# A change to a kernel

A Trainium2 kernel in raw Bass. Each change is traced through the code before it is run; then its result is given, and at the end why.

## The inputs

From the reference program:

~~~python
kernel_name = 'mk_macaron_d2_jaxref_r8_5d2359'
~~~

The reference program's inputs, by name, type and shape:

~~~text
L0_attn_hidden_states: float32 [4, 1024, 128]
L0_attn_W_in: float32 [512, 128]
L0_attn_conv_w1: float32 [256, 4]
L0_attn_conv_b1: float32 [256]
L0_attn_conv_w2: float32 [256, 4]
L0_attn_conv_b2: float32 [256]
L0_attn_conv_gates: float32 [2]
L0_attn_W_x: float32 [96, 256]
L0_attn_W_dt: float32 [256, 64]
L0_attn_b_dt: float32 [256]
L0_attn_A_log: float32 [256, 16]
L0_attn_D_param: float32 [256]
L0_attn_W_out: float32 [128, 256]
L0_ffn_W_r: float32 [128, 128]
L0_ffn_W_k: float32 [128, 128]
L0_ffn_W_v: float32 [128, 128]
L0_ffn_mu_r: float32 [128]
L0_ffn_mu_k: float32 [128]
L1_attn_gamma: float32 [128]
L1_attn_w_qkv: float32 [3072, 128]
L1_attn_w_out: float32 [128, 1024]
L1_ffn_router_w: float32 [8, 128]
L1_ffn_w1: float32 [8, 512, 128]
L1_ffn_b1: float32 [8, 512]
L1_ffn_w2: float32 [8, 128, 512]
L1_ffn_b2: float32 [8, 128]
~~~

## The kernel

This version passes the check below. Parts that the changes do not touch are left out, as marked.

~~~python
from contextlib import ExitStack
import numpy as np
# ... lines 3 to 8 stand in the diff
ALU = mybir.AluOpType
ACT = mybir.ActivationFunctionType
AX = mybir.AxisListType
P = 128
B, L, D = 4, 1024, 128
NT = B * L // P
TB = L // P
CH = 512
HALVES = L // CH
HALO = 6
LN_EPS = 1e-5
NB = 2
NS = 16
R = 64
BC = 2 * NS
KW = 4
H, DH = 8, 128
E, F = 8, 512
FC = F // P
MT = 72
XSLOTS = 8
YSLOTS = 4
assert MT % XSLOTS == 0 and MT >= 2 * NT + E - 1
class Scope:
    def __init__(self, nc, tag):
        self.nc, self.tag, self.stack, self.sems = nc, tag, ExitStack(), []
    def __enter__(self):
        return self
    def __exit__(self, *e):
        self.stack.__exit__(*e)
        if e[0] is None and self.sems:
            self.nc.clear_and_free_semaphores(self.sems)
            self.nc.all_engine_barrier()
    def sb(self, name, shape, dt=F32):
        return self.stack.enter_context(self.nc.sbuf_tensor(f"{self.tag}_{name}", shape, dt))
    def ps(self, name, shape, dt=F32):
        return self.stack.enter_context(self.nc.psum_tensor(f"{self.tag}_{name}", shape, dt))
    def sem(self, name):
        handle = self.nc.alloc_semaphore(f"{self.tag}_{name}")
        self.sems.append(handle)
        return handle
    def block(self):
        return self.stack.enter_context(self.nc.Block())
def load_phase(nc, g, A):
    with Scope(nc, "load") as s:
# ... lines 54 to 57 left out
        block = s.block()
        @block.sync
        def _(sp):
# ... lines 61 to 66 left out
        def _(act):
            for dst, name in g.weights:
                act.dma_start(dst, A[name]).then_inc(g.loaded, 16)
        @block.gpsimd
        def _(pool):
            pool.memset(g.ident[:, :], 0.0).then_inc(ident_zero, 1)
# ... lines 73 to 76 left out
        def _(dve):
            dve.memset(g.xnT[:, :, 0:HALO], 0.0).then_inc(halo_zero, 1)
def layernorm_phase(nc, g, tag, keep_tokens=False, rms_gamma=None):
    with Scope(nc, tag) as s:
# ... lines 81 to 91 left out
        waited = s.sem("waited")
# ... lines 93 to 99 left out
        block = s.block()
        @block.vector
        def _(dve):
# ... lines 103 to 106 left out
            dve.wait_ge(stats_done, B)
            dve.tensor_tensor(diff, stats[:, :, 1], stats[:, :, 4], ALU.subtract).then_inc(chain, 1)
            dve.tensor_tensor(total, stats[:, :, 1], stats[:, :, 4], ALU.add).then_inc(chain, 1)
            dve.tensor_tensor(m2, stats[:, :, 2], stats[:, :, 5], ALU.add).then_inc(chain, 1)
            dve.wait_ge(chain, 3)
            dve.tensor_tensor(diff, diff, diff, ALU.mult).then_inc(chain, 1)
            dve.tensor_scalar(mean, total, 0.5, None, ALU.mult).then_inc(chain, 1)
            dve.tensor_scalar(m2, m2, 1.0 / D, LN_EPS, ALU.mult, ALU.add).then_inc(chain, 1)
# ... lines 115 to 118 left out
            dve.reciprocal(rstd, std).then_inc(chain, 1)
            dve.wait_ge(chain, 7)
            if rms_gamma is not None:
# ... lines 122 to 124 left out
                dve.tensor_scalar(lengths, lengths, 1e-12, float(D) ** -0.5, ALU.max, ALU.mult).then_inc(chain, 1)
                dve.wait_ge(chain, 8)
                dve.reciprocal(total, lengths).then_inc(chain, 1)
                dve.wait_ge(chain, 9)
                dve.tensor_tensor(rstd, rstd, total, ALU.mult).then_inc(chain, 1)
# ... lines 130 to 141 left out
        def _(pe):
# ... lines 143 to 149 left out
        def _(act):
            act.sem_inc(psT_free, HALVES)
            act.wait_ge(var_ready, 1)
            act.activation(std, var, ACT.Sqrt).then_inc(std_ready, 1)
            if rms_gamma is not None:
                act.wait_ge(shift_ready, 1)
                with act.Fori(0, B) as b:
                    act.wait_ge(lengths_ready, b)
                    act.sem_inc(waited, 1)
                    for j in range(TB):
                        t = bass.ds(b * TB + j, 1)
                        last = act.activation(square[:, j, :], g.x[:, b * TB + j, :], ACT.Square,
                                              bias=shift[:, t], scale=rstd[:, t], accum_out=lengths[:, t])
                    last.then_inc(lengths_ready, 1)
                act.wait_ge(lengths_ready, B)
                act.activation(lengths, lengths, ACT.Sqrt).then_inc(roots_ready, 1)
            with act.Fori(0, B) as b:
                for h in range(HALVES):
                    act.wait_ge(transposed, HALVES * b + h + 1)
                    act.sem_inc(waited, 1)
                    out = g.xnT[:, b, HALO + h * CH:HALO + (h + 1) * CH]
                    if rms_gamma is None:
                        act.activation(out, psT[:, h, :], ACT.Copy).then_inc(psT_free, 1)
                    else:
                        act.activation(out, psT[:, h, :], ACT.Identity, scale=rms_gamma).then_inc(psT_free, 1)
        if keep_tokens:
            @block.sync
            def _(sp):
                for h in range(HALVES):
                    sp.sem_inc(rows_kept[h], 16)
# ... lines 180 to 184 left out
                for h in range(HALVES):
                    sp.wait_ge(rows_kept[h], 16 * (B + 1))
def ffn_phase(nc, g, tag):
    with Scope(nc, tag) as s:
# ... lines 189 to 198 left out
        ps_t = s.ps("ps_t", [P, HALVES, CH])
        consts = s.sem("consts")
        waited = s.sem("waited")
# ... lines 202 to 208 left out
        v_ready = s.sem("v_ready")
        prod_ready = s.sem("prod_ready")
        back = s.sem("back")
        added = s.sem("added")
        block = s.block()
        @block.scalar
        def _(act):
            act.wait_ge(g.loaded, g.LOADED)
            with act.Fori(0, B) as b:
                for h in range(HALVES):
                    for k in range(2):
                        act.wait_ge(mix_ready, 4 * b + 2 * h + k + 1)
                        act.sem_inc(waited, 1)
                        act.activation(part[:, k, :], g.xnT[:, b, HALO + h * CH:HALO + (h + 1) * CH], ACT.Identity,
                                       scale=mu[:, k:k + 1]).then_inc(part_ready, 1)
# ... lines 224 to 231 left out
        def _(pe):
            pe.wait_ge(g.loaded, g.LOADED)
            with pe.Fori(0, B) as b:
                for h in range(HALVES):
                    pe.wait_ge(added, HALVES * b)
# ... lines 237 to 240 left out
                for h in range(HALVES):
                    pe.wait_ge(square_ready, HALVES * b + h + 1)
                    pe.matmul(ps_v[:, h, :], w[:, 2, :], relu[:, h, :], start=True, stop=True).then_inc(v_ready, 1)
# ... lines 244 to 249 left out
        def _(dve):
            dve.wait_ge(g.loaded, g.LOADED)
            dve.tensor_scalar(one_minus[:, :], mu[:, :], -1.0, 1.0, ALU.mult, ALU.add).then_inc(consts, 1)
            dve.wait_ge(consts, 1)
            dve.sem_inc(mix_ready, 2)
            with dve.Fori(0, B) as b:
                for h in range(HALVES):
                    for k in range(2):
                        dve.wait_ge(part_ready, 4 * b + 2 * h + k + 1)
                        lo = HALO - 1 + h * CH
                        dve.scalar_tensor_tensor(out=mixed[:, h, k, :], in0=g.xnT[:, b, lo:lo + CH],
                                                 scalar=one_minus[:, k:k + 1], in1=part[:, k, :],
                                                 op0=ALU.mult, op1=ALU.add).then_inc(mix_ready, 1)
                for h in range(HALVES):
                    dve.wait_ge(gate_ready, HALVES * b + h + 1)
                    dve.wait_ge(v_ready, HALVES * b + h + 1)
                    dve.tensor_tensor(prod[:, h, :], gate[:, h, :], ps_v[:, h, :], ALU.mult).then_inc(prod_ready, 1)
                for h in range(HALVES):
                    dve.wait_ge(back, HALVES * b + h + 1)
                    x = g.x[:, bass.ds(b * TB + h * 4, 4), :]
                    dve.scalar_tensor_tensor(out=x, in0=ps_t[:, h, :].rearrange("p (j c) -> p j c", j=4), scalar=0.5,
                                             in1=x, op0=ALU.mult, op1=ALU.add).then_inc(added, 1)
def mamba_phase(nc, g, A):
    with Scope(nc, "mamba") as s:
# ... lines 274 to 302 left out
        bank = s.ps("bank", [P, 8, CH])
# ... lines 304 to 321 left out
        v_ready = s.sem("v_ready")
# ... lines 323 to 338 left out
        y_ready = s.sem("y_ready")
        projected = s.sem("projected")
        added = s.sem("added")
        block = s.block()
# ... lines 343 to 347 left out
        def _(pool):
            pool.memset(xin[:, :, 0:HALO], 0.0).then_inc(pick_steps, 1)
# ... lines 350 to 355 left out
            pool.sem_inc(read_ready, 4)
# ... lines 357 to 371 left out
        def _(act):
            act.wait_ge(g.loaded, g.LOADED)
            act.activation(gates[:, :], g.gates[:, :], ACT.Exp, accum_out=gsum[:, :]).then_inc(gate_exp, 1)
            act.activation(neg_a[:, :, :], g.a_log[:, :, :], ACT.Exp).then_inc(gate_exp, 1)
            with act.Fori(0, B) as b:
                for h in range(HALVES):
# ... lines 378 to 381 left out
                    for blk in range(NB):
                        for k in range(2):
                            act.wait_ge(conv_ready, 8 * b + 4 * h + 2 * blk + k + 1)
                            act.wait_ge(xc_ready, HALVES * b + h)
                            act.activation((silu1, silu2)[k][:, blk, :], bank[:, 2 + 2 * blk + k, :], ACT.Silu,
                                           bias=g.conv_b[:, blk, k:k + 1]).then_inc(silu_ready, 1)
                    for blk in range(NB):
                        act.wait_ge(z_ready, 4 * b + NB * h + blk + 1)
                        act.wait_ge(y_ready, NB * b)
                        act.activation(zs[:, blk, cols(h)], bank[:, 6 + blk, :], ACT.Silu).then_inc(zs_ready, 1)
                    act.wait_ge(low_ready, HALVES * b + h + 1)
                    act.activation(low[:, :], bank[0:R, 0, :], ACT.Copy).then_inc(low_copied, 1)
                    act.activation(bc_hi[:, :], bank[0:3 * BC, 1, :], ACT.Copy).then_inc(bc_split, 1)
                    act.activation(bc[0:BC, cols(h)], bank[0:BC, 1, :], ACT.Copy).then_inc(bc_split, 1)
                    act.wait_ge(bc_rest_ready, HALVES * b + h + 1)
                    act.activation(bc_mid[2 * BC:3 * BC, :], bc_rest[2 * BC:3 * BC, :], ACT.Copy).then_inc(bc_split, 1)
                    act.activation(bc[BC:2 * BC, cols(h)], bc_rest[BC:2 * BC, :], ACT.Copy).then_inc(bc_split, 1)
                    for blk in range(NB):
                        act.wait_ge(dt_ready, 4 * b + NB * h + blk + 1)
                        act.activation(v[:, blk, :], bank[:, 2 + blk, :], ACT.Identity, bias=g.b_dt[:, blk:blk + 1])\
                            .then_inc(v_ready, 1)
                    act.wait_ge(v_ready, 4 * b + NB * h + NB)
# ... lines 404 to 406 left out
                    act.activation(ex[:, :, :], mag[:, :, :], ACT.Exp, scale=-1.0).then_inc(ex_ready, 1)
                    act.wait_ge(ex_ready, HALVES * b + h + 1)
                    act.activation(ln[:, :, :], ex[:, :, :], ACT.Ln, bias=1.0).then_inc(ln_ready, 1)
# ... lines 410 to 421 left out
        def _(dve):
            dve.wait_ge(gate_exp, 2)
            dve.reciprocal(gsum[:, :], gsum[:, :]).then_inc(consts, 1)
            dve.tensor_scalar(g.neg_a[:, :, :], neg_a[:, :, :], -1.0, None, ALU.mult).then_inc(consts_done, 1)
# ... lines 426 to 430 left out
            dve.tensor_scalar(gates[:, :], gates[:, :], gsum[:, :], None, ALU.mult).then_inc(consts, 1)
            dve.wait_ge(consts, 2)
            dve.sem_inc(scanned, NB)
            with dve.Fori(0, B) as b:
                for h in range(HALVES):
# ... lines 436 to 440 left out
                    dve.scalar_tensor_tensor(out=xc[:, :, cols(h)], in0=silu2[:, :, :], scalar=gates[:, 1:2],
                                             in1=xc[:, :, cols(h)], op0=ALU.mult, op1=ALU.add).then_inc(xc_ready, 1)
                    dve.wait_ge(bc_split, 8 * b + 4 * h + 1)
                    dve.tensor_tensor(bc_rest[BC:2 * BC, :], bank[BC:2 * BC, 1, :], bc_hi[BC:2 * BC, :], ALU.subtract)
                    dve.tensor_tensor(bc_rest[2 * BC:3 * BC, :], bank[2 * BC:3 * BC, 1, :], bc_hi[2 * BC:3 * BC, :],
                                      ALU.subtract).then_inc(bc_rest_ready, 1)
                    dve.wait_ge(bc_split, 8 * b + 4 * h + 4)
                    dve.tensor_tensor(bc[2 * BC:3 * BC, cols(h)], bc_rest[2 * BC:3 * BC, :], bc_mid[2 * BC:3 * BC, :],
                                      ALU.subtract).then_inc(bc_ready, 1)
# ... lines 450 to 465 left out
                for n in range(NS):
                    for blk in range(NB):
                        dve.wait_ge(b_spread, NS * b + n + 1)
                        dve.wait_ge(scanned, NB * NS * b + NB * n + blk + 1)
                        dve.tensor_tensor(drive[:, blk, :], u[:, blk, :],
                                          bank[:, 0:2, :].rearrange("p k t -> p (k t)"), ALU.mult).then_inc(driven, 1)
                    for blk in range(NB):
# ... lines 473 to 476 left out
                        dve.tensor_tensor_scan(state[:, blk, :], decay[:, blk, :], drive[:, blk, :], 0.0,
                                               ALU.mult, ALU.add).then_inc(scanned, 1)
                for blk in range(NB):
                    dve.wait_ge(summed, NB * NS * b + NB * NS + NB)
                    dve.wait_ge(projected, b)
                    dve.scalar_tensor_tensor(out=y[:, blk, :], in0=xc[:, blk, :], scalar=g.d_param[:, blk:blk + 1],
                                             in1=bank[:, 4 + 2 * blk:6 + 2 * blk, :].rearrange("p k t -> p (k t)"),
                                             op0=ALU.mult, op1=ALU.add).then_inc(y_part, 1)
                for blk in range(NB):
                    dve.wait_ge(y_part, NB * b + blk + 1)
                    dve.wait_ge(zs_ready, 4 * b + 4)
                    dve.tensor_tensor(y[:, blk, :], y[:, blk, :], zs[:, blk, :], ALU.mult).then_inc(y_ready, 1)
                dve.wait_ge(projected, b + 1)
                xb = g.x[:, bass.ds(b * TB, TB), :]
                dve.tensor_tensor(xb, xb, bank[:, 0:2, :].rearrange("p k (j c) -> p (k j) c", c=D), ALU.add)\
                    .then_inc(added, 1)
        @block.tensor
        def _(pe):
            pe.wait_ge(consts_done, 1 + NB * 2 * KW)
            pe.wait_ge(pick_steps, 5)
            pe.sem_inc(summed, NB)
            with pe.Fori(0, B) as b:
                for h in range(HALVES):
                    pe.wait_ge(added, b)
# ... lines 501 to 509 left out
                    pe.wait_ge(v_ready, 4 * b + NB * h)
                    pe.wait_ge(silu_ready, 8 * b + 4 * h)
                    pe.wait_ge(c_copied, NS * b)
                    for blk in range(NB):
                        pe.wait_ge(x_copied, 2 * NB * b + NB * h + blk + 1)
                        for k in range(2):
                            for tap in range(KW):
                                at = HALO + h * CH - (k + 1) * (KW - 1 - tap)
# ... lines 518 to 535 left out
                pe.wait_ge(v_ready, 4 * b + 4)
# ... lines 537 to 556 left out
                pe.wait_ge(y_ready, NB * b + NB)
# ... lines 558 to 563 left out
        def _(sp):
            sp.wait_ge(added, B)
def load_experts_phase(nc, g, A):
    with Scope(nc, "fetch") as s:
        block = s.block()
        @block.sync
        def _(sp):
            for dst, name in g.late_weights:
                sp.dma_start(dst, A[name]).then_inc(g.late_loaded, 16)
def moe_route_phase(nc, g, tag):
    with Scope(nc, tag) as s:
# ... lines 575 to 579 left out
        first, second, both = field("first"), field("second"), field("both")
# ... lines 581 to 585 left out
        before = s.sb("before", [P, P], BF16)
# ... lines 587 to 622 left out
        block = s.block()
# ... lines 624 to 628 left out
        def _(pool):
# ... lines 630 to 641 left out
            pool.memset(before[:, :], 1.0).then_inc(before_zero, 1)
# ... lines 643 to 646 left out
        def _(pe):
            pe.wait_ge(g.late_loaded, g.LATE_LOADED)
            for t in range(NT):
                lo = HALO + (t % TB) * P
# ... lines 651 to 658 left out
            for T in range(2 * NT):
                if T % GROUP == 0:
                    pe.wait_ge(lists_ready, T // GROUP + 1)
# ... lines 662 to 665 left out
        def _(act):
            act.wait_ge(shifted, 1)
            act.activation(score[:, :, :], prob[:, :, :], ACT.Exp).then_inc(exp_ready, 1)
        @block.vector
        def _(dve):
# ... lines 671 to 678 left out
            dve.tensor_tensor(prob[:, :, :], logits, spread(top), ALU.subtract).then_inc(shifted, 1)
# ... lines 680 to 699 left out
            dve.tensor_tensor(g.weight[:, 0, :], p1[:, :], denom[:, :], ALU.mult).then_inc(rows_ready, 1)
            dve.tensor_tensor(g.weight[:, 1, :], p2[:, :], denom[:, :], ALU.mult).then_inc(rows_ready, 1)
# ... lines 702 to 747 left out
            dve.tensor_scalar(none[:, :], found[:, :], 0.0, float(4 * B * L), ALU.is_lt, ALU.mult).then_inc(chain, 1)
# ... lines 749 to 751 left out
            dve.tensor_tensor(found[:, :], found[:, :], none[:, :], ALU.add).then_inc(chain, 1)
# ... lines 753 to 757 left out
def moe_expert_phase(nc, g, tag):
    with Scope(nc, tag) as s:
        xs = s.sb("xs", [P, XSLOTS, D])
# ... lines 761 to 766 left out
        ps_t = s.ps("ps_t", [P, 2, CH])
# ... lines 768 to 776 left out
        y_ready = s.sem("y_ready")
        y_out = [s.sem(f"y_out{k}") for k in range(YSLOTS)]
        block = s.block()
# ... lines 780 to 790 left out
        def _(pool):
# ... lines 792 to 800 left out
            for n in range(MT):
                if n + XSLOTS - 2 < MT:
                    gather(n + XSLOTS - 2)
                pool.wait_ge(y_ready, n + 1)
# ... lines 805 to 811 left out
        def _(pe):
            def step(n, r, known):
                if on(known, 0):
# ... lines 815 to 818 left out
                    pe.transpose(ps_x[:, r % 2, 0:P], xs[:, k, :], g.ident[:, :]).then_inc(x_turned, 1)
# ... lines 820 to 833 left out
                if on(known, 3):
# ... lines 835 to 837 left out
                    pe.wait_ge(y_ready, n - 3 + 1 - 2 if known is None else max(known - 4, 0))
# ... lines 839 to 844 left out
        def _(act):
            act.sem_inc(xT_ready, 2)
            act.sem_inc(hT_ready, 2)
            def step(n, r, known):
                if on(known, 0):
# ... lines 850 to 852 left out
                    act.activation(xT[:, r % 2, :], ps_x[:, r % 2, 0:P], ACT.Copy).then_inc(xT_ready, 1)
# ... lines 854 to 861 left out
        def _(dve):
            dve.sem_inc(pre_ready, 2)
            def step(n, r, known):
# ... lines 865 to 872 left out
                if on(known, 3):
# ... lines 874 to 881 left out
                    dve.tensor_tensor(ys[:, k, :], ps_y[:, m_of(r), 0:D], g.b2[:, bass.ds(e * D, D)], ALU.add)\
                        .then_inc(y_ready, 1)
# ... lines 884 to 886 left out
def moe_combine_phase(nc, g, tag):
    with Scope(nc, tag) as s:
        GROUP = 4
        rows = s.sb("rows", [P, 2, NT, D])
        fetched = [s.sem(f"fetched{q}") for q in range(NT // GROUP)]
        half_added = s.sem("half_added")
        block = s.block()
        @block.sync
        def _(sp):
            src = g.expert_rows.rearrange("(k t p) c -> p k t c", p=P, t=NT)
            for q in range(NT // GROUP):
                some = slice(q * GROUP, (q + 1) * GROUP)
                for k in range(2):
                    sp.dma_start(rows[:, k, some, :], src[:, k, some, :]).then_inc(fetched[q], 16)
        @block.vector
        def _(dve):
            for q in range(NT // GROUP):
                dve.wait_ge(fetched[q], 16 * 2)
                for k in range(2):
                    for t in range(q * GROUP, (q + 1) * GROUP):
                        if k == 1:
                            dve.wait_ge(half_added, t + 1)
                        last = dve.scalar_tensor_tensor(out=g.x[:, t, :], in0=rows[:, k, t, :],
                                                        scalar=g.weight[:, k, t:t + 1], in1=g.x[:, t, :],
                                                        op0=ALU.mult, op1=ALU.add)
# ... lines 912 to 963 stand in the diff
            pool.memset(causal[:, :], 0.0).then_inc(mask_steps, 1)
            pool.wait_ge(mask_steps, 2)
            pool.affine_select(out=ident16[:, :], in_=ident16[:, :], compare_op=ALU.not_equal, fill=1.0,
# ... lines 967 to 1111 stand in the diff
        block = s.block()
        @block.sync
        def _(sp):
            view = out.rearrange("b (n p) c -> p (b n) c", p=P)
            for q in range(4):
                n = NT // 4
                sp.dma_start(view[:, q * n:(q + 1) * n, :], g.x[:, q * n:(q + 1) * n, :]).then_inc(stored, 16)
            sp.wait_ge(stored, 64)
class Shared:
    pass
STAGES = 6
SKIP = 0
def program(nc, A, out):
    _ = 0
    with ExitStack() as stack:
        g = Shared()
        g.x = stack.enter_context(nc.sbuf_tensor("x", [P, NT, D], F32))
        g.xnT = stack.enter_context(nc.sbuf_tensor("xnT", [P, B, HALO + L], F32))
        g.ident = stack.enter_context(nc.sbuf_tensor("ident", [P, P], F32))
        g.w_ffn = stack.enter_context(nc.sbuf_tensor("w_ffn", [P, 3, D], F32))
        g.mu = stack.enter_context(nc.sbuf_tensor("mu", [P, 2], F32))
        g.w_in = stack.enter_context(nc.sbuf_tensor("w_in", [P, 2 * NB * P], F32))
        g.w_x = stack.enter_context(nc.sbuf_tensor("w_x", [P, NB, R + 3 * BC], F32))
        g.w_dt = stack.enter_context(nc.sbuf_tensor("w_dt", [R, NB * P], F32))
        g.w_out = stack.enter_context(nc.sbuf_tensor("w_out", [P, NB, D], F32))
        g.conv_w = stack.enter_context(nc.sbuf_tensor("conv_w", [P, NB, 2 * KW], F32))
        g.conv_b = stack.enter_context(nc.sbuf_tensor("conv_b", [P, NB, 2], F32))
        g.b_dt = stack.enter_context(nc.sbuf_tensor("b_dt", [P, NB], F32))
        g.d_param = stack.enter_context(nc.sbuf_tensor("d_param", [P, NB], F32))
        g.a_log = stack.enter_context(nc.sbuf_tensor("a_log", [P, NB, NS], F32))
        g.neg_a = stack.enter_context(nc.sbuf_tensor("neg_a", [P, NB, NS], F32))
        g.gates = stack.enter_context(nc.sbuf_tensor("gates", [P, 2], F32))
# ... lines 1144 to 1147 left out
        g.loaded = stack.enter_context(nc.semaphore("loaded"))
        g.LOADED = 16 * len(g.weights)
        g.token_rows = nc.dram_tensor("token_rows", (B * L, D), F32, kind="Internal").ap()
        g.expert_rows = nc.dram_tensor("expert_rows", (2 * B * L, D), F32, kind="Internal").ap()
        load_phase(nc, g, A)
        if STAGES >= 1:
            layernorm_phase(nc, g, "ln0")
            ffn_phase(nc, g, "ffn0")
        if STAGES >= 2 and not SKIP:
            layernorm_phase(nc, g, "ln1")
            mamba_phase(nc, g, A)
        if STAGES >= 3:
            layernorm_phase(nc, g, "ln2")
            g.w1 = stack.enter_context(nc.sbuf_tensor("w1", [P, E * F], F32))
            g.w2 = stack.enter_context(nc.sbuf_tensor("w2", [P, E * F], F32))
            g.b1 = stack.enter_context(nc.sbuf_tensor("b1", [P, E * F], F32))
            g.b2 = stack.enter_context(nc.sbuf_tensor("b2", [P, E * D], F32))
            g.router = stack.enter_context(nc.sbuf_tensor("router", [P, E], F32))
            g.source = stack.enter_context(nc.sbuf_tensor("source", [P, MT], U32))
# ... lines 1167 to 1178 stand in the diff
            ffn_phase(nc, g, "ffn1")
        if STAGES >= 4:
            layernorm_phase(nc, g, "ln3", keep_tokens=True)
            moe_route_phase(nc, g, "route0")
            moe_expert_phase(nc, g, "experts0")
            moe_combine_phase(nc, g, "combine0")
        if STAGES >= 5:
            layernorm_phase(nc, g, "ln4", rms_gamma=g.gamma[:, 0:1])
            attention_phase(nc, g, A)
        if STAGES >= 6:
            layernorm_phase(nc, g, "ln5", keep_tokens=True)
            moe_route_phase(nc, g, "route1")
            moe_expert_phase(nc, g, "experts1")
            moe_combine_phase(nc, g, "combine1")
        store_phase(nc, g, out)
def laid_out(i):
    def t(a):
        return np.ascontiguousarray(np.asarray(a).T)
    def blocks(a):
        a = np.asarray(a)
        return np.ascontiguousarray(a.reshape(NB, P, -1).transpose(1, 0, 2))
    w_x = np.asarray(i["L0_attn_W_x"]).T
    return {
        "hidden": np.ascontiguousarray(np.asarray(i["L0_attn_hidden_states"]).reshape(B * L, D)),
        "w_ffn": np.stack([t(i["L0_ffn_W_r"]), t(i["L0_ffn_W_k"]), t(i["L0_ffn_W_v"])], axis=1),
        "mu": np.stack([np.asarray(i["L0_ffn_mu_r"]), np.asarray(i["L0_ffn_mu_k"])], axis=1),
        "w_in": t(i["L0_attn_W_in"]),
        "w_x": blocks(np.concatenate([w_x[:, :R]] + 3 * [w_x[:, R:]], axis=1)),
        "w_dt": t(i["L0_attn_W_dt"]),
        "w_out": blocks(t(i["L0_attn_W_out"])),
        "conv_w": blocks(np.concatenate([i["L0_attn_conv_w1"], i["L0_attn_conv_w2"]], axis=1)),
        "conv_b": blocks(np.stack([i["L0_attn_conv_b1"], i["L0_attn_conv_b2"]], axis=1)),
        "b_dt": blocks(i["L0_attn_b_dt"])[:, :, 0],
        "d_param": blocks(i["L0_attn_D_param"])[:, :, 0],
        "a_log": blocks(i["L0_attn_A_log"]),
        "w1": np.asarray(i["L1_ffn_w1"]).transpose(2, 0, 1).reshape(P, E * F),
# ... lines 1215 to 1221 stand in the diff
        "gates": np.broadcast_to(np.asarray(i["L0_attn_conv_gates"])[None], (P, 2)),
    }
def kernel(**inputs):
    import concourse.bacc as bacc
    from concourse.bass_utils import run_bass_kernel_spmd
    nc = bacc.Bacc("TRN2", target_bir_lowering=False, num_devices=1)
    arrays, aps = {}, {}
    for name, a in laid_out(inputs).items():
        a = np.ascontiguousarray(a)
        arrays[f"in_{name}"] = a
        aps[name] = nc.dram_tensor(f"in_{name}", a.shape, mybir.dt.from_np(a.dtype), kind="ExternalInput").ap()
    out = nc.dram_tensor("out_x", (B, L, D), F32, kind="ExternalOutput").ap()
    program(nc, aps, out)
    r = run_bass_kernel_spmd(nc, [arrays], core_ids=[0])
    return r.results[0]["out_x"]
~~~

## The check

Each version is built for the chip and then run in the instruction-level simulator with its race detector on. The run must end, and the outputs must be finite and agree with the reference within bounds. A version can fail by a data race, a semaphore race, a deadlock, NaN or inf, wrong values, a read of memory that it has not written, or a refusal by the build. The simulator fills memory that was never written with NaN and refuses most reads of bytes that still belong to an earlier tile. The race detector takes semaphore waits and drains, with what follows from them, as order. Queue order serves between TensorE's matmuls and transposes, except in the row-tile case below; on another engine it does not order a compute instruction's write after an earlier compute instruction's read, whatever the distance. It also counts as data races, when nothing orders them, two engines on one PSUM bank and 32-partition quadrant, reads included; two matmuls from different row tiles of one tiling mode into one bank and quadrant; and two Pool instructions in which different Q7 cores both read or both write the same 16 partitions, the cores being counted from each operand's start partition. A wait on an engine's compute instruction covers its earlier compute instructions. Most reads of SBUF or PSUM bytes last written under another tensor's name are refused, padding included.

## Change 1, to the kernel above

~~~diff
--- before.py
+++ after.py
@@ -3,6 +3,7 @@
 import concourse.bass as bass
 from concourse import mybir
 F32 = mybir.dt.float32
+F32R = mybir.dt.float32r
 BF16 = mybir.dt.bfloat16
 I32 = mybir.dt.int32
 U32 = mybir.dt.uint32
@@ -912,52 +913,62 @@
                         if k == 0:
                             last.then_inc(half_added, 1)
 def attention_phase(nc, g, A):
-    order = [("Q", 0), ("T", 0), ("S", 2), ("Q", 1), ("T", 1), ("S", 3), ("Q", 2), ("T", 2), ("S", 4), ("Q", 3),
-             ("T", 3), ("S", 5), ("PV", 0), ("T", 4), ("S", 6), ("PR", 0), ("T", 5), ("S", 7), ("Q", 4), ("T", 6),
-             ("Q", 5), ("T", 7), ("S", TB), ("PV", 1), ("S", TB + 1), ("PR", 1)]
-    parts = [[(lo, min(lo + 4, i + 1)) for lo in range(0, i + 1, 4)] for i in range(TB)]
-    upto = [sum(len(p) for p in parts[:i + 1]) for i in range(TB)]
-    NQ, NG = 6, TB // 4
-    with Scope(nc, "attn") as s:
-        xs = s.sb("xs", [P, L])
-        w = s.sb("w", [P, 2, 3 * DH])
-        q = s.sb("q", [P, 2, L])
-        k = s.sb("k", [P, 2, L])
-        v = s.sb("v", [P, 2, TB * DH])
-        probs = s.sb("probs", [P, 2, L])
-        pT = [s.sb(f"pT{G}", [P, 4 * (G + 1), CH]) for G in range(NG)]
-        oT = s.sb("oT", [P, NG, CH])
-        neg_max = s.sb("neg_max", [P, 2])
-        row_sum = s.sb("row_sum", [P, 2, TB])
-        inv_sum = s.sb("inv_sum", [P, NG, 4])
-        ident16 = s.sb("ident16", [P, P], BF16)
-        causal = s.sb("causal", [P, P], BF16)
-        ps_s = s.ps("ps_s", [P, 2, L])
-        ps_t = s.ps("ps_t", [P, 2, CH])
-        ps_q = s.ps("ps_q", [P, CH])
-        ps_o = s.ps("ps_o", [P, CH])
-        mask_steps = s.sem("mask_steps")
-        x_staged = s.sem("x_staged")
-        w_staged = s.sem("w_staged")
-        waited = s.sem("waited")
-        proj_ready = s.sem("proj_ready")
-        proj_copied = s.sem("proj_copied")
-        scores_ready = s.sem("scores_ready")
-        max_ready = s.sem("max_ready")
-        probs_ready = s.sem("probs_ready")
-        turned = s.sem("turned")
-        pT_copied = s.sem("pT_copied")
-        pv_ready = s.sem("pv_ready")
-        oT_copied = s.sem("oT_copied")
-        out_ready = s.sem("out_ready")
-        inv_ready = s.sem("inv_ready")
-        added = s.sem("added")
-        block = s.block()
-        def heads(eng, run):
-            with eng.Fori(0, B) as b:
-                with eng.Fori(0, H // 2) as pair:
-                    for slot in range(2):
-                        run(b * H + pair * 2 + slot, b, pair * 2 + slot, slot)
+    STEPS = 2 * TB
+    PAIRS = H // 2
+    projections = {1: ("y", 1, 0), 3: ("y", 1, 1), 5: ("v", 0, 0), 7: ("v", 0, 1),
+                   9: ("y", 2, 0), 11: ("y", 2, 1), 13: ("v", 0, 2), 15: ("v", 0, 3)}
+    number = {s: n for n, s in enumerate(sorted(projections))}
+    FIRST = 6
+    V_CHUNKS = 4
+    parts = [[(lo, min(lo + 4, s % TB + 1)) for lo in range(0, s % TB + 1, 4)] for s in range(STEPS)]
+    upto = [sum(len(p) for p in parts[:s + 1]) for s in range(STEPS)]
+    UNITS = upto[-1]
+    PASSES = ((0, 0), (0, 1), (1, 0))
+    with Scope(nc, "attn") as s_:
+        xk = s_.sb("xk", [P, 2, 2, L], F32R)
+        xs = s_.sb("xs", [P, 2, L], F32R)
+        m_all = s_.sb("m_all", [P, 2, H * D], F32R)
+        n_all = s_.sb("n_all", [P, 2, H * D], F32R)
+        m = s_.sb("m", [P, 2, 2, D], F32R)
+        y = s_.sb("y", [P, 2, 2, L], F32R)
+        v = s_.sb("v", [P, 2, TB, 2 * D])
+        probs = s_.sb("probs", [P, 2, L])
+        pT = s_.sb("pT", [P, 2, L])
+        neg_max = s_.sb("neg_max", [P, 2])
+        row_sum = s_.sb("row_sum", [P, 4])
+        inv_sum = s_.sb("inv_sum", [P, 2])
+        ident16 = s_.sb("ident16", [P, P], BF16)
+        causal = s_.sb("causal", [P, P], BF16)
+        ps_s = s_.ps("ps_s", [P, 2, L])
+        ps_t = s_.ps("ps_t", [P, 2, CH])
+        ps_p = s_.ps("ps_p", [P, CH])
+        ps_o = s_.ps("ps_o", [P, CH])
+        mask_steps = s_.sem("mask_steps")
+        folded = s_.sem("folded")
+        fold_hi = s_.sem("fold_hi")
+        fold_lo = s_.sem("fold_lo")
+        x_hi = s_.sem("x_hi")
+        x_lo = s_.sem("x_lo")
+        x_staged = s_.sem("x_staged")
+        m_staged = s_.sem("m_staged")
+        waited = s_.sem("waited")
+        y_ready = s_.sem("y_ready")
+        y_hi = s_.sem("y_hi")
+        y_lo = s_.sem("y_lo")
+        v_ready = s_.sem("v_ready")
+        v_copied = s_.sem("v_copied")
+        proj_taken = s_.sem("proj_taken")
+        scores_ready = s_.sem("scores_ready")
+        max_ready = s_.sem("max_ready")
+        probs_ready = s_.sem("probs_ready")
+        turned = s_.sem("turned")
+        pT_copied = s_.sem("pT_copied")
+        pv_ready = s_.sem("pv_ready")
+        inv_ready = s_.sem("inv_ready")
+        added = s_.sem("added")
+        block = s_.block()
+        def sequence(G):
+            return 0 if isinstance(G, int) else (G // PAIRS) % B
         @block.gpsimd
         def _(pool):
             pool.memset(ident16[:, :], 0.0).then_inc(mask_steps, 1)
@@ -967,145 +978,204 @@
                                base=0, pattern=[[-1, P]], channel_multiplier=1).then_inc(mask_steps, 1)
             pool.affine_select(out=causal[:, :], in_=causal[:, :], compare_op=ALU.is_ge, fill=-1e30,
                                base=0, pattern=[[-1, P]], channel_multiplier=1).then_inc(mask_steps, 1)
-            def stage_w(it, h, slot):
-                pool.wait_ge(proj_ready, NQ * it)
+            def stage_x(b, slot):
+                x = g.xnT[:, b, HALO:HALO + L]
+                pool.wait_ge(v_ready, V_CHUNKS * PAIRS * b + 1)
                 pool.sem_inc(waited, 1)
-                pool.tensor_copy(w[:, slot, :], g.w_qkv[:, bass.ds(h * 3 * DH, 3 * DH)]).then_inc(w_staged, 1)
+                pool.tensor_copy(xk[:, slot, 0, :], x).then_inc(x_hi, 1)
+                pool.wait_ge(x_hi, b + 1)
+                pool.sem_inc(waited, 1)
+                pool.tensor_tensor(xk[:, slot, 1, :], x, xk[:, slot, 0, :].bitcast(F32), ALU.subtract)\
+                    .then_inc(x_lo, 1)
+                pool.wait_ge(x_lo, b + 1)
+                pool.sem_inc(waited, 1)
+                pool.tensor_copy(xs[:, :, :], xk[:, slot, :, :]).then_inc(x_staged, 1)
+            def stage_m(head, h, slot):
+                pool.wait_ge(y_ready, 2 * head + 2)
+                pool.sem_inc(waited, 1)
+                pool.tensor_copy(m[:, slot, :, :], m_all[:, :, bass.ds(h * D, D)]).then_inc(m_staged, 1)
             with pool.Fori(0, B) as b:
-                pool.wait_ge(proj_ready, NQ * H * b + NQ)
-                pool.sem_inc(waited, 1)
-                pool.tensor_copy(xs[:, :], g.xnT[:, b, HALO:HALO + L]).then_inc(x_staged, 1)
-                with pool.Fori(0, H // 2) as pair:
+                stage_x(b, b % 2)
+                pool.wait_ge(fold_lo, 1)
+                with pool.Fori(0, PAIRS) as pair:
                     for slot in range(2):
-                        stage_w(b * H + pair * 2 + slot, pair * 2 + slot, slot)
-            stage_w(B * H, 0, 0)
-        def project(eng, it, c, slot):
-            eng.wait_ge(proj_copied, NQ * it + c)
-            if c == 0:
-                eng.wait_ge(w_staged, it + 1)
-            if c < 4:
-                last = eng.matmul(ps_q[:, :], w[:, slot, (c // 2) * DH:(c // 2 + 1) * DH],
-                                  xs[:, (c % 2) * CH:(c % 2 + 1) * CH], start=True, stop=True)
-            else:
-                for j in range(4):
-                    t = (c - 4) * 4 + j
-                    last = eng.matmul(ps_q[:, j * DH:(j + 1) * DH], xs[:, t * P:(t + 1) * P],
-                                      w[:, slot, 2 * DH:3 * DH], start=True, stop=True)
-            last.then_inc(proj_ready, 1)
-        def scores(eng, it, i, slot):
-            eng.wait_ge(proj_copied, NQ * it + 4)
-            eng.wait_ge(probs_ready, TB * it + i + 1)
-            n = (i + 1) * P
-            for lo in range(0, n, CH):
-                hi = min(lo + CH, n)
-                last = eng.matmul(ps_s[:, i % 2, lo:hi], q[:, slot, i * P:(i + 1) * P], k[:, slot, lo:hi],
-                                  start=True, stop=(hi < n))
-            last = eng.matmul(ps_s[:, i % 2, i * P:n], ident16[:, :], causal[:, :], start=False, stop=True)
-            last.then_inc(scores_ready, 1)
+                        stage_m(b * H + pair * 2 + slot, pair * 2 + slot, slot)
+            stage_m(B * H, 0, 0)
         @block.tensor
         def _(pe):
-            pe.sem_inc(proj_ready, NQ)
+            def project_y(G, c, n, head, slot):
+                pe.wait_ge(proj_taken, n + 1)
+                pe.wait_ge(m_staged, head + 1)
+                b = sequence(G)
+                for k, (one, two) in enumerate(PASSES):
+                    last = pe.matmul(ps_p[:, :], m[:, slot, one, :], xk[:, b % 2, two, c * CH:(c + 1) * CH],
+                                     start=(k == 0), stop=(k == 2))
+                last.then_inc(y_ready, 1)
+            def project_v(G, c, n):
+                pe.wait_ge(proj_taken, n + 1)
+                pe.wait_ge(x_staged, sequence(G) + 1)
+                pair = 0 if isinstance(G, int) else G % PAIRS
+                for j in range(2):
+                    t = 2 * c + j
+                    for k, (one, two) in enumerate(PASSES):
+                        last = pe.matmul(ps_p[:, j * 2 * D:(j + 1) * 2 * D], xs[:, one, t * P:(t + 1) * P],
+                                         n_all[:, two, bass.ds(pair * 2 * D, 2 * D)], start=(k == 0), stop=(k == 2))
+                last.then_inc(v_ready, 1)
+            def scores(G, s, head, slot):
+                i = s % TB
+                t = G * STEPS + s
+                pe.wait_ge(y_lo, 2 * head + i // 4 + 1)
+                pe.wait_ge(probs_ready, t + 1)
+                b = sequence(G)
+                n = (i + 1) * P
+                for lo in range(0, n, CH):
+                    hi = min(lo + CH, n)
+                    wide = max(hi, lo + 2 * P)
+                    for k, (one, two) in enumerate(PASSES):
+                        pe.matmul(ps_s[:, i % 2, lo:wide], y[:, slot, one, i * P:(i + 1) * P],
+                                  xk[:, b % 2, two, lo:wide], start=(k == 0), stop=(hi < n and k == 2))
+                pe.matmul(ps_s[:, i % 2, i * P:n], ident16[:, :], causal[:, :], start=False, stop=True)\
+                    .then_inc(scores_ready, 1)
+            def turn(G, s):
+                pe.wait_ge(probs_ready, G * STEPS + s + 3)
+                for n, (lo, hi) in enumerate(parts[s]):
+                    u = upto[s] - len(parts[s]) + n
+                    pe.wait_ge(pT_copied, UNITS * G + u + 1)
+                    for j in range(lo, hi):
+                        last = pe.transpose(ps_t[:, u % 2, (j - lo) * P:(j - lo + 1) * P],
+                                            probs[:, s % 2, j * P:(j + 1) * P], g.ident[:, :])
+                    last.then_inc(turned, 1)
+            def values(G, s):
+                i = s % TB
+                pe.wait_ge(pT_copied, UNITS * G + upto[s] + 2)
+                pe.wait_ge(v_copied, V_CHUNKS * G + V_CHUNKS)
+                pe.wait_ge(added, G * STEPS + s + 2)
+                for j in range(i + 1):
+                    last = pe.matmul(ps_o[:, 0:D], pT[:, s % 2, j * P:(j + 1) * P],
+                                     v[:, G % 2, j, (s // TB) * D:(s // TB + 1) * D], start=(j == 0), stop=(j == i))
+                last.then_inc(pv_ready, 1)
+            pe.sem_inc(v_ready, 1)
+            pe.sem_inc(y_ready, 4)
+            pe.sem_inc(pv_ready, 2)
+            pe.wait_ge(g.late_loaded, g.LATE_LOADED)
+            for h in range(H):
+                at = slice((h % 4) * D, (h % 4 + 1) * D)
+                w = slice(h * D, (h + 1) * D)
+                pe.matmul(ps_s[:, 0, (h // 4) * CH:(h // 4 + 1) * CH][:, at], g.w_qkv[:, 0, w], g.w_qkv[:, 1, w],
+                          start=True, stop=True)
+                last = pe.matmul(ps_s[:, 1, (h // 4) * CH:(h // 4 + 1) * CH][:, at], g.w_qkv[:, 2, w], g.w_o[:, w],
+                                 start=True, stop=True)
+            last.then_inc(folded, 1)
+            pe.wait_ge(fold_lo, 2)
             pe.wait_ge(x_staged, 1)
             pe.wait_ge(mask_steps, 4)
-            for c in range(NQ):
-                project(pe, 0, c, 0)
-            scores(pe, 0, 0, 0)
-            scores(pe, 0, 1, 0)
-            def head(it, b, h, slot):
-                for what, i in order:
-                    if what == "Q":
-                        project(pe, it + 1, i, 1 - slot)
-                    elif what == "S":
-                        scores(pe, it + i // TB, i % TB, slot if i < TB else 1 - slot)
-                    elif what == "T":
-                        pe.wait_ge(probs_ready, TB * it + i + 3)
-                        for n, (lo, hi) in enumerate(parts[i]):
-                            u = upto[i] - len(parts[i]) + n
-                            pe.wait_ge(pT_copied, upto[-1] * it + u + 1)
-                            for j in range(lo, hi):
-                                last = pe.transpose(ps_t[:, u % 2, (j - lo) * P:(j - lo + 1) * P],
-                                                    probs[:, i % 2, j * P:(j + 1) * P], g.ident[:, :])
-                            last.then_inc(turned, 1)
-                    elif what == "PV":
-                        pe.wait_ge(pT_copied, upto[-1] * it + upto[4 * i + 3] + 2)
-                        pe.wait_ge(proj_copied, NQ * it + NQ)
-                        pe.wait_ge(added, NG * it + i)
-                        for j in range(4 * i + 4):
-                            lo = max(0, j - 4 * i) * P
-                            last = pe.matmul(ps_o[:, lo:CH], v[:, slot, j * DH:(j + 1) * DH], pT[i][:, j, lo:CH],
-                                             start=(j == 0), stop=(j == 4 * i + 3))
-                        last.then_inc(pv_ready, 1)
-                    else:
-                        pe.wait_ge(oT_copied, NG * it + i + 1)
-                        for j in range(4):
-                            last = pe.matmul(ps_o[:, j * D:(j + 1) * D], oT[:, i, j * P:(j + 1) * P],
-                                             g.w_o[:, bass.ds(h * D, D)], start=True, stop=True)
-                        last.then_inc(out_ready, 1)
-            heads(pe, head)
-        def take_projection(act, it, c, slot):
-            act.wait_ge(proj_ready, NQ * it + c + 1 + NQ)
-            if c < 4:
-                dst = (q, k)[c // 2][:, slot, (c % 2) * CH:(c % 2 + 1) * CH]
-            else:
-                dst = v[:, slot, (c - 4) * CH:(c - 3) * CH]
-            act.activation(dst, ps_q[:, :], ACT.Copy, scale=DH ** -0.5 if c < 2 else 1.0).then_inc(proj_copied, 1)
-        def exponentials(act, it, i, slot):
-            act.wait_ge(max_ready, TB * it + i + 1)
-            n = (i + 1) * P
-            act.activation(probs[:, i % 2, 0:n], ps_s[:, i % 2, 0:n], ACT.Exp, bias=neg_max[:, i % 2:i % 2 + 1],
-                           accum_out=row_sum[:, slot, i:i + 1]).then_inc(probs_ready, 1)
+            for c in range(2):
+                project_y(0, c, c, 0, 0)
+            for c in range(V_CHUNKS):
+                project_v(0, c, 2 + c)
+            for s in range(2):
+                scores(0, s, 0, 0)
+            with pe.Fori(0, B * PAIRS) as G:
+                for s in range(STEPS):
+                    r = s + 2
+                    scores(G + r // STEPS, r % STEPS, 2 * G + r // TB, (r // TB) % 2)
+                    turn(G, s)
+                    if s > 0:
+                        values(G, s - 1)
+                    if s in projections:
+                        kind, ahead, c = projections[s]
+                        n = FIRST + 8 * G + number[s]
+                        if kind == "y":
+                            project_y(G + ahead // 2, c, n, 2 * G + ahead, ahead % 2)
+                        else:
+                            project_v(G + 1, c, n)
+                values(G, STEPS - 1)
         @block.scalar
         def _(act):
+            def take_y(c, head, slot):
+                act.wait_ge(y_ready, 2 * head + c + 1 + 4)
+                act.activation(y[:, slot, 0, c * CH:(c + 1) * CH], ps_p[:, :], ACT.Copy).then_inc(y_hi, 1)
+            def take_v(G, c):
+                act.wait_ge(v_ready, V_CHUNKS * G + c + 1 + 1)
+                act.sem_inc(waited, 1)
+                act.activation(v[:, G % 2, 2 * c:2 * c + 2, :].rearrange("p t c -> p (t c)"), ps_p[:, :], ACT.Copy)\
+                    .then_inc(proj_taken, 1)
+                act.sem_inc(v_copied, 1)
+            def exponentials(G, s):
+                t = G * STEPS + s
+                i = s % TB
+                act.wait_ge(max_ready, t + 1)
+                n = (i + 1) * P
+                act.activation(probs[:, s % 2, 0:n], ps_s[:, s % 2, 0:n], ACT.Exp, bias=neg_max[:, s % 2:s % 2 + 1],
+                               accum_out=row_sum[:, s % 4:s % 4 + 1]).then_inc(probs_ready, 1)
             act.sem_inc(probs_ready, 2)
-            for c in range(NQ):
-                take_projection(act, 0, c, 0)
-            exponentials(act, 0, 0, 0)
-            exponentials(act, 0, 1, 0)
-            def head(it, b, h, slot):
-                for what, i in order:
-                    if what == "Q":
-                        take_projection(act, it + 1, i, 1 - slot)
-                    elif what == "S":
-                        act.wait_ge(pT_copied, upto[-1] * it + upto[i - 2] + 2)
-                        exponentials(act, it + i // TB, i % TB, slot if i < TB else 1 - slot)
-                    elif what == "PV":
-                        act.wait_ge(pv_ready, NG * it + i + 1)
-                        act.activation(oT[:, i, :], ps_o[:, :], ACT.Copy).then_inc(oT_copied, 1)
-            heads(act, head)
-        def maxima(dve, it, i):
-            dve.wait_ge(scores_ready, TB * it + i + 1)
-            dve.tensor_reduce(neg_max[:, i % 2:i % 2 + 1], ps_s[:, i % 2, 0:(i + 1) * P], AX.X, ALU.max, negate=True)\
-               .then_inc(max_ready, 1)
+            act.wait_ge(folded, 1)
+            act.activation(m_all[:, 0, :], ps_s[:, 0, :], ACT.Copy, scale=DH ** -0.5).then_inc(fold_hi, 1)
+            act.activation(n_all[:, 0, :], ps_s[:, 1, :], ACT.Copy).then_inc(fold_hi, 1)
+            for c in range(2):
+                take_y(c, 0, 0)
+            for c in range(V_CHUNKS):
+                take_v(0, c)
+            for s in range(2):
+                exponentials(0, s)
+            with act.Fori(0, B * PAIRS) as G:
+                for s in range(STEPS):
+                    act.wait_ge(turned, UNITS * G + upto[s])
+                    exponentials(G + (s + 2) // STEPS, (s + 2) % STEPS)
+                    if s in projections:
+                        kind, ahead, c = projections[s]
+                        if kind == "y":
+                            take_y(c, 2 * G + ahead, ahead % 2)
+                        else:
+                            take_v(G + 1, c)
         @block.vector
         def _(dve):
+            def rest_of_y(c, head, slot):
+                dve.wait_ge(y_hi, 2 * head + c + 1)
+                dve.tensor_tensor(y[:, slot, 1, c * CH:(c + 1) * CH], ps_p[:, :],
+                                  y[:, slot, 0, c * CH:(c + 1) * CH].bitcast(F32), ALU.subtract).then_inc(y_lo, 1)
+                dve.sem_inc(proj_taken, 1)
+            def maxima(G, s):
+                dve.wait_ge(scores_ready, G * STEPS + s + 1)
+                dve.tensor_reduce(neg_max[:, s % 2:s % 2 + 1], ps_s[:, s % 2, 0:(s % TB + 1) * P], AX.X, ALU.max,
+                                  negate=True).then_inc(max_ready, 1)
+            def add(G, s):
+                t = G * STEPS + s
+                dve.wait_ge(inv_ready, t + 1)
+                dve.wait_ge(pv_ready, t + 3)
+                x = g.x[:, (G // PAIRS) * TB + s % TB, :]
+                dve.scalar_tensor_tensor(out=x, in0=ps_o[:, 0:D], scalar=inv_sum[:, s % 2:s % 2 + 1], in1=x,
+                                         op0=ALU.mult, op1=ALU.add).then_inc(added, 1)
             dve.sem_inc(pT_copied, 2)
-            maxima(dve, 0, 0)
-            maxima(dve, 0, 1)
-            def head(it, b, h, slot):
-                for what, i in order:
-                    if what == "S":
-                        maxima(dve, it + i // TB, i % TB)
-                    elif what == "T":
-                        G = i // 4
-                        for n, (lo, hi) in enumerate(parts[i]):
-                            u = upto[i] - len(parts[i]) + n
-                            dve.wait_ge(turned, upto[-1] * it + u + 1)
-                            dve.wait_ge(pv_ready, NG * it)
-                            dve.tensor_copy(pT[G][:, lo:hi, (i % 4) * P:(i % 4 + 1) * P],
-                                            ps_t[:, u % 2, 0:(hi - lo) * P].rearrange("p (j c) -> p j c", c=P))\
-                               .then_inc(pT_copied, 1)
-                    elif what == "PR":
-                        dve.wait_ge(probs_ready, TB * it + 4 * i + 4 + 2)
-                        dve.reciprocal(inv_sum[:, i, :], row_sum[:, slot, 4 * i:4 * i + 4]).then_inc(inv_ready, 1)
-                        dve.wait_ge(inv_ready, NG * it + i + 1)
-                        dve.wait_ge(out_ready, NG * it + i + 1)
-                        for j in range(4):
-                            x = g.x[:, b * TB + (4 * i + j), :]
-                            last = dve.scalar_tensor_tensor(out=x, in0=ps_o[:, j * D:(j + 1) * D],
-                                                            scalar=inv_sum[:, i, j:j + 1], in1=x,
-                                                            op0=ALU.mult, op1=ALU.add)
-                        last.then_inc(added, 1)
-            heads(dve, head)
+            dve.sem_inc(added, 2)
+            dve.sem_inc(proj_taken, 1)
+            for k, (to, scale) in enumerate(((m_all, DH ** -0.5), (n_all, 1.0))):
+                dve.wait_ge(fold_hi, k + 1)
+                dve.scalar_tensor_tensor(out=to[:, 1, :], in0=ps_s[:, k, :], scalar=scale, in1=to[:, 0, :].bitcast(F32),
+                                         op0=ALU.mult, op1=ALU.subtract).then_inc(fold_lo, 1)
+            for c in range(2):
+                rest_of_y(c, 0, 0)
+            for s in range(2):
+                maxima(0, s)
+            with dve.Fori(0, B * PAIRS) as G:
+                for s in range(STEPS):
+                    t = G * STEPS + s
+                    maxima(G + (s + 2) // STEPS, (s + 2) % STEPS)
+                    dve.wait_ge(probs_ready, t + 3)
+                    dve.wait_ge(added, t + 1)
+                    dve.reciprocal(inv_sum[:, s % 2:s % 2 + 1], row_sum[:, s % 4:s % 4 + 1]).then_inc(inv_ready, 1)
+                    for n, (lo, hi) in enumerate(parts[s]):
+                        u = upto[s] - len(parts[s]) + n
+                        dve.wait_ge(turned, UNITS * G + u + 1)
+                        dve.wait_ge(pv_ready, t + 1)
+                        dve.tensor_copy(pT[:, s % 2, lo * P:hi * P], ps_t[:, u % 2, 0:(hi - lo) * P])\
+                            .then_inc(pT_copied, 1)
+                    if s > 0:
+                        add(G, s - 1)
+                    if s in projections and projections[s][0] == "y":
+                        _, ahead, c = projections[s]
+                        rest_of_y(c, 2 * G + ahead, ahead % 2)
+                add(G, STEPS - 1)
 def store_phase(nc, g, out):
     with Scope(nc, "store") as s:
         stored = s.sem("stored")
@@ -1167,12 +1237,12 @@
             g.target = stack.enter_context(nc.sbuf_tensor("target", [P, MT], U32))
             g.weight = stack.enter_context(nc.sbuf_tensor("weight", [P, 2, NT], F32))
             g.owner = stack.enter_context(nc.sbuf_tensor("owner", [1, MT], I32))
-            g.w_qkv = stack.enter_context(nc.sbuf_tensor("w_qkv", [P, H * 3 * DH], F32))
+            g.w_qkv = stack.enter_context(nc.sbuf_tensor("w_qkv", [P, 3, H * D], F32))
             g.w_o = stack.enter_context(nc.sbuf_tensor("w_o", [P, H * D], F32))
             g.gamma = stack.enter_context(nc.sbuf_tensor("gamma", [P, 1], F32))
             g.late_loaded = stack.enter_context(nc.semaphore("late_loaded"))
             g.late_weights = [(g.w1[:, :], "w1"), (g.w2[:, :], "w2"), (g.b1[:, :], "b1"), (g.b2[:, :], "b2"),
-                              (g.router[:, :], "router"), (g.w_qkv[:, :], "w_qkv"), (g.w_o[:, :], "w_o"),
+                              (g.router[:, :], "router"), (g.w_qkv[:, :, :], "w_qkv"), (g.w_o[:, :], "w_o"),
                               (g.gamma[:, :], "gamma")]
             g.LATE_LOADED = 16 * len(g.late_weights)
             load_experts_phase(nc, g, A)
@@ -1215,7 +1285,7 @@
         "w2": np.asarray(i["L1_ffn_w2"]).reshape(E, D, FC, P).transpose(3, 0, 2, 1).reshape(P, E * F),
         "b1": np.broadcast_to(np.asarray(i["L1_ffn_b1"]).reshape(1, E * F), (P, E * F)),
         "b2": np.broadcast_to(np.asarray(i["L1_ffn_b2"]).reshape(1, E * D), (P, E * D)),
-        "w_qkv": np.asarray(i["L1_attn_w_qkv"]).reshape(3, H, DH, D).transpose(3, 1, 0, 2).reshape(D, 3 * H * DH),
+        "w_qkv": np.asarray(i["L1_attn_w_qkv"]).reshape(3, H, DH, D).transpose(2, 0, 1, 3).reshape(DH, 3, H * D),
         "w_o": np.asarray(i["L1_attn_w_out"]).reshape(D, H, DH).transpose(2, 1, 0).reshape(DH, H * D),
         "gamma": np.asarray(i["L1_attn_gamma"])[:, None],
         "router": t(i["L1_ffn_router_w"]),
~~~

### Trace

1. Hunks in order.
   - `F32R` dtype is added.
   - The attention buffers become `xk`, `xs`, `m_all`, `n_all`, `m`, `y`, `v`, `probs`, `pT`. PSUM holds `ps_s` (4 banks), `ps_t` (2), `ps_p` (1), `ps_o` (1). Some of the semaphores are new, `proj_taken` and `v_copied` among them.
   - Pool gets `stage_x` and `stage_m`.
   - PE gets a weight fold, `project_y`, `project_v`, `scores`, `turn`, `values`.
   - Act gets `take_y`, `take_v`, `exponentials`.
   - DVE gets `rest_of_y`, `maxima`, `add`.
   - `g.w_qkv` becomes `[P, 3, H*D]`, and its host layout changes.

2. Space. PSUM is 4+2+1+1 = 8 banks, exactly full. In SBUF, `xk`, `y`, `v` take 16384 each; `xs`, `m_all`, `n_all`, `probs`, `pT` take 8192 each; `m` takes 2048 and the masks 512. That is about 92.7 KB. The printed persistent tensors add about 111.7 KB, so the total is near 204.4 KB against about 212,800 bytes. Over 8 KB remain, less a few omitted tensors. It fits on the printed lines.

3. Does the algebra hold? `transpose(2, 0, 1, 3)` puts DH on partitions. The fold gives M[a,b] = sum over d of wq[d,a]·wk[d,b]. `project_y` contracts a, and `scores` contracts b with `xk`. N = wv^T·wo is used by `project_v`. The scale enters `m_all` hi by activation, and lo through `scalar=scale`, subtract hi. The values are consistent.

4. Fold order. Act waits `folded` 1 and reads `ps_s[:, 0]`, then `ps_s[:, 1]`. DVE waits `fold_hi` 1, then 2, so the two engines sit on different banks. PE waits `fold_lo` 2 before `scores` writes `ps_s`, and Pool waits `fold_lo` 1 before it reads `m_all`. This closes.

5. Staging. `stage_m(head)` waits `y_ready >= 2*head+2`, with 4 preset. Head 0 needs 2, head 1 needs 4, and head 2 needs 6, which is both chunks of head 0. `stage_x(1)` waits `v_ready` 17: the preset 1 plus 16 projections, reached at the end of G=2. G=3 then projects head 8 with `m_staged` 9, and `stage_m(8)` needs `y_ready` 18 = 4+14, heads 0 to 6. The last, head 32, needs 33, supplied by `stage_m(B * H, 0, 0)`. There is no cycle. `xk` slot 0 is rewritten for b=2 only after `v_ready` 33, when PE is past sequence 0.

6. Scores and softmax at t=0, t=8, t=255. `probs_ready >= t+1` with preset 2 means exponentials through t-2 are done, which frees the `ps_s` slot and, through `scores_ready`, `neg_max`. `wide` extends i=0 to column 256 and i=4 to 768, inside the same slot; the extra columns are never read. `row_sum` has four slots: `exponentials(t)` waits `max_ready` t+1, and `maxima(t)` is queued after the reciprocal of t-4. `probs` reuse is held by `turned` at `upto[s]`.

7. Transposes and values. UNITS is 24, so the parity of `u % 2` survives between trips. `pT_copied >= u+1` with preset 2 frees unit u-2. The `pT` rewrite waits `pv_ready >= t+1`, so values of t-2 are done. `ps_o` is freed by `added >= t+2`, with adds through t-1. `inv_sum` waits `added >= t+1`. In `g.x`, the second head's add comes eight steps later and is covered by that same wait. All close.

8. `y` slots. Head 2G+2 is projected at s=9 and s=11. Its predecessor's last scores are issued at s=5, earlier on PE, so `y_ready` covers them. `v` for G+1 goes to the slot last read by `values(G-1, 15)`, also covered.

9. Is `v_copied` a completion signal? The lines are `.then_inc(proj_taken, 1)` on the activation and then `act.sem_inc(v_copied, 1)` apart. The Trainium skill (PSUM page, engine and sequencer instructions) says a trailing sequencer increment fires once earlier instructions are dispatched, not completed. Here other waits help: chunk 3 is taken at s=15 and first read at i=6, by when later `probs_ready` waits cover it. Chunk 0 is taken at s=5 of the previous trip and is covered likewise. So this use does no harm.

10. Is `proj_taken` safe for `y`? In `rest_of_y`, the `tensor_tensor` reads `ps_p[:, :]` and carries `.then_inc(y_lo, 1)`; a separate `dve.sem_inc(proj_taken, 1)` follows. No wait on `y_lo` and no drain stands between them.
    - First trip: DVE presets 1 and PE writes chunk 0 (n=0).
    - Act copies it and raises `y_hi` to 1. DVE dispatches the subtract and then raises `proj_taken` to 2.
    - PE in `project_y(0, 1, 1, 0, 0)` waits `proj_taken >= 2` and `m_staged >= 1`; the second was already met for chunk 0. It then writes `ps_p` with `start=True`.
    - Does another wait cover the DVE read? Between the two projections PE has no `y_lo` wait, so only the separate increment orders them.

11. A middle place is `project_v(0, 0, 2)`, which waits `proj_taken >= 3`, the separate increment after chunk 1. `x_staged` does not depend on DVE's read. The same gap stands here: PE may write the one bank of `ps_p` while DVE reads it. In the main loop, the scores and turns two steps later often bring DVE waits in between, so the startup is the exposed place.

12. Can different increments meet one `proj_taken` wait? Each projection waits for the previous taking, so Act's and DVE's increments are serialized by PE. The counts 1, 2, 3, then 4 to 7 agree with n+1 for n = 0 to 6. No separate semaphore fault appears.

13. New operands. The F32R tensors feeding matmuls are written under F32R names, and hi is read back by `.bitcast(F32)`. Pool touches only SBUF. The Trainium skill does not bar these writes. Register expressions such as `(G // PAIRS) % B` depend on the builder, and nothing printed refuses them.

14. Weighing. Slots, counts, algebra and space all close. What remains is the startup read of `ps_p` by DVE against PE's next projection, ordered only by a sequencer increment after an unfinished engine instruction. If the detector counted that increment as covering the earlier DVE work, the version would pass. By the skill's rule it does not, so a data race on `ps_p` is the forecast.

Verdict before the run: it fails with a data race (chance of passing: 42 in 100).

### Result

The version failed with a data race.

~~~text
PsumBankConflict: PSUM bank conflict (core 0): PE WRITE(attn_ps_p) and the earlier DVE READ(attn_ps_p) both use PSUM bank 6, partitions 0-31, and nothing orders them: the earlier instruction is DVE instruction #1091 and engine PE is only synchronized with DVE instructions through #1090.
Prior Instruction I-8573 : DVE TensorTensor wait:S[attn_y_hi]>=1 out=[dt.float32r@attn_y_set+1024:[[4096, 128], [1, 512]]] in=[dt.float32@attn_ps_p_set:[[512, 128], [1, 512]], dt.float32@attn_y_set:[[4096, 128], [1, 512]]] op=AluOpType.subtract  update:S[attn_y_lo]++1
Current Instruction I-7554 :  PE Matmult wait:S[attn_m_staged]>=1 out=[dt.float32@attn_ps_p_set:[[512, 128], [1, 512]]] in=[dt.float32r@attn_xk_set+512:[[4096, 128], [1, 512]], dt.float32r@attn_m_set:[[512, 128], [1, 128]]] start_tensor_calc=True stop_tensor_calc=False tile_size=(128, 128) tile_position=(0, 0) 
~~~

## Trying a fix

Step 10 found this: DVE's subtract #1091 carries `y_lo`, while the separate `proj_taken` increment vouches only through #1090, so PE's next matmul meets its `ps_p` read in bank 6. A completion wait must precede that increment. `take_v` gives `v_copied` the same slip, also mended.

~~~diff
--- before.py
+++ after.py
@@ -1100,6 +1100,7 @@
                 act.sem_inc(waited, 1)
                 act.activation(v[:, G % 2, 2 * c:2 * c + 2, :].rearrange("p t c -> p (t c)"), ps_p[:, :], ACT.Copy)\
-                    .then_inc(proj_taken, 1)
-                act.sem_inc(v_copied, 1)
+                    .then_inc(v_copied, 1)
+                act.wait_ge(v_copied, V_CHUNKS * G + c + 1)
+                act.sem_inc(proj_taken, 1)
             def exponentials(G, s):
                 t = G * STEPS + s
@@ -1135,4 +1136,5 @@
                 dve.tensor_tensor(y[:, slot, 1, c * CH:(c + 1) * CH], ps_p[:, :],
                                   y[:, slot, 0, c * CH:(c + 1) * CH].bitcast(F32), ALU.subtract).then_inc(y_lo, 1)
+                dve.wait_ge(y_lo, 2 * head + c + 1)
                 dve.sem_inc(proj_taken, 1)
             def maxima(G, s):
~~~

Both takings of `ps_p` now finish before `proj_taken` rises, so PE's overwrite follows them. `y_lo` has no preset and reaches 2 * head + c + 1; `v_copied` likewise reaches 4 * G + c + 1. Each new wait needs only its engine's preceding instruction, so no cycle arises, and no space is added. The remaining risk is a fault that the first stop hid, in the main loop's counts or the split products' accuracy. Chance of passing: 77 in 100.

The patched version passed the check.

The pass confirms that the patch cures the fault; it was not run on a chip. With it, DVE and Act each wait until their own taking completes. No run tested the `take_v` hunk alone, and step 9 had found that use covered, so it may add order beyond need. "A completion wait must precede that increment" is too strong: PE could wait on `y_lo` itself.

## Why change 1 failed

The deciding rule is on the PSUM page of the Trainium skill: a sequencer instruction waits only for earlier ones to be dispatched, so a trailing increment is no completion signal.

Before the change, `project` waited on `proj_copied`, which was attached to the Act activation that read `ps_q`.

A chip is exposed too. The skill says that a TensorE write and a VectorE read on one bank and quadrant at once raise `PSUM_COLLISION` and can return wrong data; how often the overlap would occur is not run.

The trace in hindsight. Step 10 decided it and holds. The result settles the doubt in step 14: the detector does not count the separate increment as covering the engine work before it. The gap of step 11, before `project_v(0, 0, 2)`, is not named by the message; the patched version closes it with the same wait, since `rest_of_y` also takes chunk 1. Step 13 rested partly on unseen builder behaviour for register expressions; the message shows that the build got through.

To carry over. When a buffer's release is signalled by a standalone `sem_inc` after an engine instruction, check whether a completion wait or an explicit drain stands between them or another wait covers the access. If none of these holds, the release does not order the next writer after that access.
